# A change to a kernel

A Trainium2 kernel in raw Bass. Each change is traced through the code before it is run; then its result is given, and at the end why.

## The inputs

From the reference program:

~~~python
kernel_name = 'mk_seq_postln_d1_jaxref_r8_bf8921'
_drawn_inputs = setup_inputs
def setup_inputs(seed: int=0):
    np.random.seed(seed)
    _w = jnp.asarray
    def _L0_attn_setup():
        import jax, jax.numpy as jnp
        import numpy as np
        DIM = 128
        HEADS = 16
        DIM_HEAD = 64
        key = jax.random.key(seed)
        ks = jax.random.split(key, 6)
        inner = HEADS * DIM_HEAD
        s = lambda fan_in: 1.0 / np.sqrt(fan_in)
        return {'x': jax.random.normal(ks[0], (4, 512, DIM), dtype=jnp.float32), 'W_qkv': jax.random.normal(ks[1], (DIM, inner * 3), dtype=jnp.float32) * s(DIM), 'W_f': jax.random.normal(ks[2], (DIM_HEAD, DIM_HEAD), dtype=jnp.float32) * s(DIM_HEAD), 'b_f': jax.random.normal(ks[3], (DIM_HEAD,), dtype=jnp.float32) * 0.01, 'W_out': jax.random.normal(ks[4], (inner, DIM), dtype=jnp.float32) * s(inner), 'b_out': jax.random.normal(ks[5], (DIM,), dtype=jnp.float32) * 0.01}
    _L0_attn_in = _L0_attn_setup()
    def _L0_ffn_setup():
        import jax, jax.numpy as jnp
        import numpy as np
        NUM_EXPERTS = 8
        TOP_K = 2
        key = jax.random.key(seed)
        ks = jax.random.split(key, 6)
        B, S, D, F = (2, 256, 128, 512)
        E = NUM_EXPERTS
        sd = 1.0 / np.sqrt(D)
        sf = 1.0 / np.sqrt(F)
        return {'x': jax.random.normal(ks[0], (B, S, D), dtype=jnp.float32), 'gate_w': jax.random.normal(ks[1], (E, D), dtype=jnp.float32) * sd, 'w1': jax.random.uniform(ks[2], (F, E, D), dtype=jnp.float32, minval=-sd, maxval=sd), 'b1': jax.random.uniform(ks[3], (E, F), dtype=jnp.float32, minval=-sd, maxval=sd), 'w2': jax.random.uniform(ks[4], (D, E, F), dtype=jnp.float32, minval=-sf, maxval=sf), 'b2': jax.random.uniform(ks[5], (E, D), dtype=jnp.float32, minval=-sf, maxval=sf)}
    _L0_ffn_in = _L0_ffn_setup()
    _d = {'L0_attn_x': _L0_attn_in['x'], 'L0_attn_W_qkv': _L0_attn_in['W_qkv'], 'L0_attn_W_f': _L0_attn_in['W_f'], 'L0_attn_b_f': _L0_attn_in['b_f'], 'L0_attn_W_out': _L0_attn_in['W_out'], 'L0_attn_b_out': _L0_attn_in['b_out'], 'L0_ffn_gate_w': _L0_ffn_in['gate_w'], 'L0_ffn_w1': _L0_ffn_in['w1'], 'L0_ffn_b1': _L0_ffn_in['b1'], 'L0_ffn_w2': _L0_ffn_in['w2'], 'L0_ffn_b2': _L0_ffn_in['b2']}
    _x0 = _d['L0_attn_x']
    _d['L0_attn_x'] = jax.random.normal(jax.random.fold_in(jax.random.key(seed), 1), (8, 512, 128), dtype=_x0.dtype)
    del _x0
    return _d
def setup_inputs(seed=0):
    import zlib
    import numpy as np
    out = dict(_drawn_inputs(seed))
    spreads = {}
    factors = {'L0_attn_b_f': 8.0, 'L0_attn_b_out': 4.464, 'L0_ffn_b1': 7.025, 'L0_ffn_b2': 4.959}
    for name, (base, spread) in spreads.items():
        noise = np.random.default_rng([zlib.crc32(name.encode()), seed]).standard_normal(out[name].shape)
        drawn = base * np.exp(spread * noise) if base else spread * noise
        out[name] = jnp.asarray(drawn.astype(out[name].dtype))
    for name, factor in factors.items():
        out[name] = (out[name] * factor).astype(out[name].dtype)
    return out
~~~

## The kernel

This version passes the check below. Parts that the changes do not touch are left out, as marked.

~~~python
from contextlib import ExitStack
import numpy as np
import concourse.bass as bass
from concourse import mybir
ALU = mybir.AluOpType
ACT = mybir.ActivationFunctionType
AX_X = mybir.AxisListType.X
F32 = mybir.dt.float32
F32R = mybir.dt.float32r
BF16 = mybir.dt.bfloat16
I32 = mybir.dt.int32
U32 = mybir.dt.uint32
ds = bass.ds
P = 128
D = 128
B, S = 8, 512
N = B * S
TILES = S // P
H, DH = 16, 64
HD = H * DH
CH = HD // P
E, F = 8, 512
FC = F // P
TOPK = 2
PIECES = TILES * TOPK
BLK = 256
NBLK = (N * TOPK + E * (BLK - 1)) // BLK
REGION = N + BLK
SAFE = 6
EARLY = -(-(SAFE * S * TOPK - E * (BLK - 1)) // BLK)
LATE = NBLK - EARLY
ERAS = (4, SAFE, B - 1, B)
def whole(batches):
# ... lines 34 to 41 stand in the diff
XS_ROWS = E * REGION + BLK
NOWHERE = E * REGION
LN_EPS = 1e-5
NORM_EPS = 1e-6
RSQRT_SEED = float(0x5F3759DF)
SLOTS = 6
ROW_SLOTS = 10
KT_SLOTS = 4
W_ROW = 2 * F + FC + D
SPLIT_AT = {1: ((0, 2), (1, 5)), **{b: ((b, 3),) for b in range(2, B)}}
W_SLOTS = 8
_C = {}
_at = 0
for _name, _n in (("ident", P), ("tri", P), ("ones", P), ("mask", CH * 32), ("iota", E), ("dest", B * TILES * TOPK),
                  ("first", E), ("block", NBLK), ("step", 16), ("turn", len(ERAS) * E), ("take", 2), ("spread", HD)):
    _C[_name] = (_at, _at + _n)
    _at += _n
C_COLS = _at
QUAD = 32
def shape_constants():
    c = np.zeros((P, C_COLS), np.float32)
    def put(name, value):
        lo, hi = _C[name]
# ... lines 65 to 84 left out
def program(nc, x, xT, wqkvT, wf, bf, wout, bout, gwT, w12, consts, out):
    ctx = ExitStack()
    with ctx:
        def sb(name, shape, dt=F32):
            return ctx.enter_context(nc.sbuf_tensor(name, shape, dt))
        def pb(name, shape, dt=F32):
            return ctx.enter_context(nc.psum_tensor(name, shape, dt))
        def sem(name):
            return ctx.enter_context(nc.semaphore(name))
# ... lines 94 to 96 left out
        cst = sb("cst", [P, _C["spread"][0]])
        def con(name, rows=P):
            lo, hi = _C[name]
            return cst[0:rows, lo:hi]
# ... lines 101 to 123 left out
        bout_col = sb("bout_col", [P, 1])
        gw = sb("gw", [P, E])
        gwc = sb("gwc", [P, E])
        ones_b = sb("ones_b", [P, P], BF16)
        tri_b = sb("tri_b", [P, P], BF16)
        ksd = sb("ksd", [P, CH, QUAD])
        rn = sb("rn", [P, 2, S])
        r_hi, r_rest = sb("r_hi", [P, S], F32R), sb("r_rest", [P, S])
        spread = sb("spread", [P, CH, P], F32R)
# ... lines 133 to 145 left out
        rank = sb("rank", [P, TILES, E])
        picked = sb("picked", [P, TILES, TOPK, E])
        posf = sb("posf", [P, TILES, TOPK])
# ... lines 149 to 155 stand in the diff
        taken = sb("taken", [1, 1 + 2 * E])
        share = sb("share", [1, 2 * E])
        left = sb("left", [1, len(ERAS) * E])
        at_row = sb("at_row", [1, len(ERAS) * E])
        jump = sb("jump", [1, len(ERAS) * E])
        endi = sb("endi", [1, E], I32)
        past = [sb(f"past{i}", [1, LATE * len(ERAS) * E]) for i in range(2)]
        tab = sb("tab", [1, 3, NBLK])
        tabi = sb("tabi", [1, 2, NBLK], I32)
        wqkvT_sb = q_act[:, :, :].rearrange("p c s -> p (c s)")[:, 0:3 * HD].rearrange("p (c d) -> p c d", d=D)
# ... lines 166 to 172 left out
        hT = [q_space[:, v * FC * BLK:(v + 1) * FC * BLK].rearrange("p (c s) -> p c s", c=FC) for v in range(2)]
        yrow = [q_space[:, 2 * FC * BLK + 2 * u * D:2 * FC * BLK + 2 * (u + 1) * D].rearrange("p (c d) -> p c d", d=D) for u in range(SLOTS)]
        xrow = [space[:, 2 * u * ROW:2 * (u + 1) * ROW].rearrange("p (c d) -> p c d", d=ROW)
# ... lines 176 to 179 left out
        b2_bc = [w[:, None, 2 * F + FC:].broadcast_to([P, 2, D]) for w in w_raw]
        w2_all = x_raw[:, :, :].rearrange("p c d -> p (c d)")
        x1_space = x1[:, :, :].rearrange("p c d -> p (c d)")
        pair = [space[:, i * TILES * TOPK * D:(i + 1) * TILES * TOPK * D].rearrange("p (t k d) -> p t k d", k=TOPK, d=D)
                for space, i in ((x1_space, 0), (x1_space, 1), (x1_space, 2), (x1_space, 3), (qn_space, 0), (qn_space, 1), (vo, 0), (vo, 1))]
        psA = pb("psA", [P, 2, 1024])
        psG = pb("psG", [P, 2, 512])
# ... lines 187 to 190 left out
        psO_z = psO[:, :].rearrange("p (t d) -> p t d", d=D)
        psS_c = psS[:, TILES * E:(2 * TILES + 1) * E].rearrange("p (t e) -> p t e", e=E)
        psX2 = [psG[:, 0, 0:BLK], psO[:, 0:BLK]]
        psH = [psA[:, v, :].rearrange("p (c s) -> p c s", c=FC) for v in range(2)]
        psY2 = [bank[:, 0:2 * D].rearrange("p (t d) -> p t d", d=D) for bank in (psG[:, 1, :], psS)]
        def bank_of(n):
            return n % 2 if n >= PAIRED else 0
        def before(n):
            return n if n <= PAIRED else n - 1
        in_ident, in_bf, in_c, in_fold, in_x0, in_x, in_small = (
            sem(n) for n in ("in_ident", "in_bf", "in_c", "in_fold", "in_x0", "in_x", "in_small"))
        cleared, zero_ready, filled = (sem(n) for n in ("cleared", "zero_ready", "filled"))
        cast, fold_pe, fold_hi, fold_lo, mean_pe, gwc_ready = (
            sem(n) for n in ("cast", "fold_pe", "fold_hi", "fold_lo", "mean_pe", "gwc_ready"))
        xT_h, xT_l, x_h, x_l = (sem(n) for n in ("xT_h", "xT_l", "x_h", "x_l"))
        kT_pe, kT_done, kr_pe, k_h, k_l, q_pe, q_done, g_pe, g_done, m_pe, m_first, m_second = (
            sem(n) for n in ("kT_pe", "kT_done", "kr_pe", "k_h", "k_l", "q_pe", "q_done", "g_pe", "g_done", "m_pe", "m_first", "m_second"))
        ksum_done, ks_done, n_pe, n_step, qn_done, o_pe, zT_done = (
            sem(n) for n in ("ksum_done", "ks_done", "n_pe", "n_step", "qn_done", "o_pe", "zT_done"))
        z_pe, l_pe, c_pe, st_step, ln_step, x1_done, route, exp_done, table = (
            sem(n) for n in ("z_pe", "l_pe", "c_pe", "st_step", "ln_step", "x1_done", "route", "exp_done", "table"))
        e_x, e_w, e_out = ([sem(f"{n}{u}") for u in range(ROW_SLOTS)] for n in ("e_x", "e_w", "e_out"))
        e_T, e_Th, e_Tl, e_up, e_gelu, e_down, e_y0, e_y1, e_y = (
            sem(n) for n in ("e_T", "e_Th", "e_Tl", "e_up", "e_gelu", "e_down", "e_y0", "e_y1", "e_y"))
        in_w1 = [sem(f"in_w1_{i}") for i in range(2)]
        w1_h, w1_l = sem("w1_h"), sem("w1_l")
        w1_out = [sem(f"w1_out{i}") for i in range(2)]
        wb_in, w2_in = sem("wb_in"), sem("w2_in")
        in_xr0, in_fold_q, in_fold_v, tab_step = (sem(n) for n in ("in_xr0", "in_fold_q", "in_fold_v", "tab_step"))
        r_h, r_l, bc_pe, in_spread, spread_ready = (sem(n) for n in ("r_h", "r_l", "bc_pe", "in_spread", "spread_ready"))
        warmed, ends, padded, filled_rows = sem("warmed"), sem("ends"), sem("padded"), sem("filled_rows")
        scattered_2 = [sem(f"scattered_{i}") for i in range(2)]
        scattered_last, cleared_row = [sem(f"scattered{o}") for o in (B - 2, B - 1)], sem("cleared_row")
# ... lines 224 to 229 stand in the diff
            def __init__(self, eng, which, done):
                self.eng, self.which, self.n = eng, which, done
            def __call__(self, ins):
                ins.then_inc(self.which, 1)
                self.n = self.n + 1
            def wait(self):
                self.eng.wait_ge(self.which, self.n)
# ... lines 237 to 241 left out
        @block.sync
        def _(sp):
            wqkv_v = wqkvT.rearrange("(c p) d -> p c d", p=P)
# ... lines 245 to 250 stand in the diff
            wout_v = wout.rearrange("(c a p) n -> a p c n", a=2, p=DH)
            for a in range(2):
                sp.dma_start(woutd[DH * a:DH * a + DH, :, a, :], wout_v[a]).then_inc(in_fold_v, 16)
            sp.dma_start(x_raw[:, 0:TILES, :], x_v[:, 0:TILES, :]).then_inc(in_xr0, 16)
            sp.dma_start(spread_raw[:, :, :], consts[:, _C["spread"][0]:C_COLS].rearrange("p (c d) -> p c d", d=P)).then_inc(in_spread, 16)
            sp.dma_start(xT_raw[:, S:N], xT[:, S:]).then_inc(in_x, 16)
            sp.dma_start(x_raw[:, TILES:, :], x_v[:, TILES:, :]).then_inc(in_x, 16)
            sp.wait_ge(zero_ready, 2)
            sp.dma_start(xs[NOWHERE:NOWHERE + BLK, :].rearrange("(p f) c -> p f c", p=P), zeros[:, :, :]).then_inc(filled, 16)
            def load_w1(ex):
                sp.dma_start(w1_raw[ex % 2], w12[ex, :, 0:F]).then_inc(in_w1[ex % 2], 16)
            sp.dma_start(wb[:, :, 2 * F:2 * F + FC], w12[:, :, F:F + FC]).then_inc(wb_in, 16)
            sp.dma_start(wb[:, :, 2 * F + FC:], w12[:, :, F + FC + FC * D:]).then_inc(wb_in, 16)
# ... lines 264 to 272 left out
            sp.dma_start(w2_all.rearrange("p (e n) -> p e n", e=E), w12[:, :, F + FC:F + FC + FC * D].rearrange("e p n -> p e n")).then_inc(w2_in, 16)
# ... lines 274 to 277 left out
            def load_weights(n):
                expert = sp.value_load(tabi[0:1, 0, n:n + 1], min_val=0, max_val=E - 1)
                if n >= W_SLOTS:
                    sp.wait_ge(e_y, n - W_SLOTS + 1)
                sp.dma_start(w_raw[n % W_SLOTS], wb[ds(expert, 1), :, :].rearrange("a p n -> (a p) n")).then_inc(e_w[n % W_SLOTS], 16)
            def load_rows(n):
                first = sp.value_load(tabi[0:1, 1, n:n + 1], min_val=0, max_val=NOWHERE)
# ... lines 285 to 333 left out
        def _(pool):
# ... lines 335 to 347 left out
            low(xT_lo[:, :], xT_raw[:, 0:S], xT_hi[:, :]).then_inc(xT_l, 1)
            for b in range(B + 1):
# ... lines 350 to 357 left out
                        pool.wait_ge(o_pe, CH * (b - 1) + 4)
                    scatter(b - 2, range(TILES, PIECES))
                if b + 1 < B:
# ... lines 361 to 369 stand in the diff
                if 4 <= n < 4 + PIECES:
                    scatter(B - 1, (n - 4,))
                store(n)
        @block.tensor
        def _(pe):
            mm = pe.matmul
            def three(outp, a_hi, a_lo, b_hi, b_lo, start=True, stop=True):
                mm(outp, a_hi, b_hi, start=start, stop=False)
                mm(outp, a_hi, b_lo, start=False, stop=False)
                return mm(outp, a_lo, b_hi, start=False, stop=stop)
            pe.wait_ge(zero_ready, 1)
            for _ in range(10):
                mm(psS[:, 0:P], zeros[:, 0, 0:P], zeros[:, 0, 0:P], start=True, stop=True)
            pe.wait_ge(in_fold, 48)
            for c in range(CH):
                last = mm(psA[:, 1, c * P:(c + 1) * P], wqkvT_sb[:, CH + c, :], wfd[:, :], start=True, stop=True)
                if c % 4 == 3:
                    last.then_inc(fold_pe, 1)
            def fold_queries():
                pe.wait_ge(in_fold_q, 16)
                for c in range(CH):
                    last = mm(psG[:, c // 4, c % 4 * P:(c % 4 + 1) * P], wqkvT_sb[:, c, :], wfd[:, :], start=True, stop=True)
                last.then_inc(fold_pe, 1)
            def gate_mean():
                pe.wait_ge(in_c, 16)
                pe.wait_ge(in_small, 32)
                mm(psS[:, 0:E], con("ones"), gw[:, :], start=True, stop=True).then_inc(mean_pe, 1)
            def fold_values():
                pe.wait_ge(in_fold_v, 48)
                pe.wait_ge(cast, 6)
                for cc in range(CH):
# ... lines 401 to 404 left out
                    last = mm((psO, psS, psG[:, 0, :], psG[:, 1, :])[cc // 2][:, cc % 2 * 256:(cc % 2 + 1) * 256],
# ... lines 406 to 408 left out
            def logits(p):
                pe.wait_ge(zT_done, p + 1)
                pe.wait_ge(route, ROUTE_STEPS * p)
                for j in range(TILES):
                    last = mm(psS_l[:, j, :], zT[:, j * P:(j + 1) * P], gwc[:, :], start=True, stop=True)
                last.then_inc(l_pe, 1)
                for j in range(TILES):
                    last = pe.transpose(psO_z[:, j, :], zT[:, j * P:(j + 1) * P], con("ident"))
                last.then_inc(z_pe, 1)
            def ranks(o):
                pe.wait_ge(route, ROUTE_STEPS * o + HOT_AT)
                mm(psS_c[:, :, :], tri_b[:, :], hot_sum[:, :, :], start=True, stop=False)
                for j in range(TILES):
                    last = mm(psS_c[:, j + 1:, :], ones_b[:, :], hot_sum[:, j:j + 1, :].broadcast_to([P, TILES - j, E]),
                              start=False, stop=j == TILES - 1)
                last.then_inc(c_pe, 1)
            def attention(b):
                cur, prev = b < B, 1 <= b <= B
# ... lines 427 to 436 left out
                def turn_keys(c):
# ... lines 438 to 448 left out
                    for t in range(TILES):
                        at = slice(t * P, (t + 1) * P)
                        last = pe.transpose(bankA[2 + c % 2][:, at], kT[:, (CH * b + c) % KT_SLOTS, at], con("ident"))
# ... lines 452 to 478 left out
                def norms():
# ... lines 480 to 485 left out
                    for c in range(CH):
                        at = slice(c % 4 * QUAD, (c % 4 + 1) * QUAD)
                        last = mm(psG[at, 1, :], ksd[:, c, :], q_act[:, c, :], start=c < 4, stop=c >= 4, tile_position=(0, c % 4 * QUAD))
                    last.then_inc(n_pe, 1)
                def gram(h, tiles):
                    if tiles[0] == 0:
                        if h == 0:
                            pe.wait_ge(x_l, b + 1)
                            pe.wait_ge(k_l, CH * (b + 1))
                            if b == 0:
                                pe.wait_ge(fold_lo, 6)
                        else:
                            pe.wait_ge(n_step, N_STEPS * b + 1)
                    cols = slice(h * 512, (h + 1) * 512)
                    for t in tiles:
                        last = three(psG[:, h, :], x_hi[:, t, :], x_lo[:, t, :], k_hi[:, t, cols], k_lo[:, t, cols],
                                     start=t == 0, stop=t == TILES - 1)
                    if tiles[-1] == TILES - 1:
                        last.then_inc(g_pe, 1)
                def mix(half):
                    pe.wait_ge(g_done, 2 * b + half + 1)
                    for i in range(H // 2):
                        h, a = half * H // 2 + i, i % 2
                        last = mm(bankA[2 + half][a * DH:(a + 1) * DH, i // 2 * D:(i // 2 + 1) * D], gm[:, h * DH:(h + 1) * DH],
                                  vo[:, h * D:(h + 1) * D], start=True, stop=True, tile_position=(0, a * DH))
                    last.then_inc(m_pe, 1)
# ... lines 512 to 516 left out
                for c in range(CH):
# ... lines 518 to 527 left out
                    if prev and c:
                        output(c - 1)
                if prev:
                    output(CH - 1)
                if cur:
                    if b == 0:
                        fold_values()
                    for c in range(CH // 2):
                        queries(c)
                    if prev:
# ... lines 538 to 549 stand in the diff
                attention(b)
            def turn_rows(n):
                pe.wait_ge(e_x[n % ROW_SLOTS], 16 * (n // ROW_SLOTS) + 16)
# ... lines 553 to 556 left out
                for c in range(2):
                    last = pe.transpose(psX2[bank_of(n)][:, c * P:(c + 1) * P], xrow[n % ROW_SLOTS][:, c, 0:D], con("ident"))
                last.then_inc(e_T, 1)
# ... lines 560 to 565 left out
            def first_layer(n):
                v = n % 2
                u = n % W_SLOTS
                pe.wait_ge(e_Tl, n + 1)
                pe.wait_ge(e_w[u], 16 * (n // W_SLOTS) + 16)
                if n >= 2:
                    pe.wait_ge(e_gelu, FC * (n - 1))
                at = slice(v * BLK, (v + 1) * BLK)
                for c in range(FC):
                    three(psH[v][:, c, :], w1_slot[u][:, c * P:(c + 1) * P], w1_slot[u][:, F + c * P:F + (c + 1) * P],
                          xT_hi[:, at], xT_lo[:, at]).then_inc(e_up, 1)
            def second_layer(n, expert):
                v = n % 2
                pe.wait_ge(e_gelu, FC * (n + 1))
                if n >= 1:
                    pe.wait_ge(e_y0, before(n))
# ... lines 582 to 587 stand in the diff
                    turn_rows(n)
                if 1 <= n <= NBLK:
                    first_layer(n - 1)
                if n == 1:
                    logits(B - 1)
                if n >= 2:
                    second_layer(n - 2, expert)
                if 1 <= n <= NBLK:
                    expert = choose(n - 1)
# ... lines 597 to 599 left out
        def _(act):
            def hi(out_, in_, func=ACT.Copy, **kw):
                return act.activation(out_, in_, func, **kw)
            act.wait_ge(cleared, 1)
            for r in (0, DH):
                act.dma_start(wfd[r:r + DH, r:r + DH], wf).then_inc(in_fold, 16)
# ... lines 606 to 614 stand in the diff
            hi(xT_hi[:, :], xT_raw[:, 0:S]).then_inc(xT_h, 1)
            for i in range(2):
                act.wait_ge(fold_pe, i + 1)
                hi(wk_hi[:, i * 512:(i + 1) * 512], psA[:, 1, i * 512:(i + 1) * 512]).then_inc(fold_hi, 1)
# ... lines 619 to 622 left out
            def fill(o):
# ... lines 624 to 626 left out
                hi(rows_2[o % 2][:, :, :, 0:D], x1[:, o * TILES:(o + 1) * TILES, None, :].broadcast_to([P, TILES, TOPK, D]), scale=0.5).then_inc(filled_rows, 1)
            def first_norm(p):
                act.wait_ge(ln_step, LN_STEPS * (p + 1))
                for j in range(TILES):
                    act.activation(x1[:, p * TILES + j, :], psO_z[:, j, :], ACT.Identity,
                                   bias=ln[:, 3, j:j + 1], scale=ln[:, 1, j:j + 1]).then_inc(x1_done, 1)
            def attention(b):
                cur, prev = b < B, 1 <= b <= B
                p = b - 1
                def key(c):
# ... lines 637 to 641 left out
                    hi(kT[:, n % KT_SLOTS, :], bankA[c % 2], ACT.Relu, bias=bf_col[:, 0:1]).then_inc(kT_done, 1)
                def key_hi(c):
# ... lines 644 to 646 left out
                    hi(k_hi[:, :, c * P:(c + 1) * P], bankA[2 + c % 2].rearrange("p (t d) -> p t d", d=P)).then_inc(k_h, 1)
# ... lines 648 to 664 left out
                for c in range(CH):
# ... lines 666 to 669 left out
                    for ex, at in SPLIT_AT.get(b, ()):
                        if c == at:
# ... lines 672 to 674 left out
                            hi(w1_split[ex % 2][:, 0:F], w1_raw[ex % 2]).then_inc(w1_h, 1)
                    if b == 0 and c == 4:
                        act.wait_ge(fold_pe, 3)
                        hi(wq_hi[:, :], psG[:, :, :].rearrange("p a s -> p (a s)")).then_inc(fold_hi, 1)
# ... lines 679 to 683 left out
                if cur:
                    if prev:
                        first_norm(p)
                    if b + 1 < B:
# ... lines 688 to 690 left out
                        hi(xT_hi[:, :], xT_raw[:, (b + 1) * S:(b + 2) * S]).then_inc(xT_h, 1)
                    if prev:
                        exponents(p)
                    for h in range(2):
                        act.wait_ge(g_pe, 2 * b + h + 1)
                        if h == 0:
                            act.wait_ge(m_pe, 2 * b)
# ... lines 698 to 707 stand in the diff
            for b in range(B + 1):
# ... lines 709 to 715 stand in the diff
                    act.activation(pair[g][:, t, 1, :], pair[g][:, t, 0, :], ACT.Identity,
                                   bias=ln[:, 3, i:i + 1], scale=ln[:, 1, i:i + 1]).then_inc(f_norm, 1)
                act.wait_ge(f_norm, TILES * g + some)
                act.dma_start(out_v[:, g * TILES:g * TILES + some, :], pair[g][:, 0:some, 1, :]).then_inc(f_out[g], 16)
            def gelu(n):
                v, u = n % 2, n % W_SLOTS
                act.wait_ge(e_w[u], 16 * (n // W_SLOTS) + 16)
                for c in range(FC):
                    act.wait_ge(e_up, FC * n + c // 2 * 2 + 2)
                    if c == 0 and n >= 2:
                        act.wait_ge(e_down, n - 1)
                    act.activation(hT[v][:, c, :], psH[v][:, c, :], ACT.Gelu_apprx_tanh,
                                   bias=w_raw[u][:, 2 * F + c:2 * F + c + 1]).then_inc(e_gelu, 1)
            for n in range(NBLK + 1):
                if n < NBLK:
                    act.wait_ge(e_T, n + 1)
                    if n >= 2:
                        act.wait_ge(e_up, FC * (n - 1))
                    v = n % 2
                    hi(xT_hi[:, v * BLK:(v + 1) * BLK], psX2[bank_of(n)], scale=2.0).then_inc(e_Th, 1)
# ... lines 736 to 747 left out
        def _(dve):
            def lo(out_, full_, hi_):
                return dve.tensor_tensor(out_, full_, hi_.bitcast(F32), ALU.subtract)
            def norm_steps(step, cols):
                v, y, t, nb = (ln[:, i, cols] for i in range(4))
                step(dve.tensor_scalar(v, mv[:, cols, 1], LN_EPS, None, ALU.add))
                step.wait()
                step(dve.tensor_scalar(y.bitcast(I32), v.bitcast(I32), -0.5, RSQRT_SEED, ALU.mult, ALU.add))
                for _ in range(3):
                    step.wait()
                    step(dve.tensor_tensor(t, y, y, ALU.mult))
                    step.wait()
                    step(dve.scalar_tensor_tensor(t, t, -0.5, v, ALU.mult, ALU.mult))
                    step.wait()
                    step(dve.scalar_tensor_tensor(y, t, 1.5, y, ALU.add, ALU.mult))
                step.wait()
                step(dve.scalar_tensor_tensor(nb, mv[:, cols, 0], -1.0, y, ALU.mult, ALU.mult))
            dve.memset(zeros[:, :, :], 0.0).then_inc(zero_ready, 1)
            dve.wait_ge(zero_ready, 1)
            dve.memset(zeros[:, :, D:D + 1].bitcast(I32), 65535).then_inc(zero_ready, 1)
            for rows_ in rows_2:
                dve.memset(rows_[:, :, :, :], 0.0).then_inc(cast, 1)
            dve.memset(hot_sum[:, :, :], 0.0).then_inc(cast, 1)
            for t_ in (*run, *run_e, taken, jump):
                dve.memset(t_[:, :], 0.0).then_inc(cleared_row, 1)
            dve.wait_ge(cleared_row, 6)
            for i in range(2):
# ... lines 775 to 795 stand in the diff
                    old, new = pair[i % 2], pair[(i + 1) % 2]
                    tb(dve.tensor_tensor(new[:, 16:16 + n], old[:, 16:16 + n], old[:, 16 - by:16 - by + n], ALU.add))
                    tb.wait()
                return pair[len(shifts) % 2]
            def place_blocks(cum, n):
                eras = n // E
                tb(dve.scalar_tensor_tensor(at_row[:, 0:n].rearrange("p (a e) -> p a e", e=E), at_row[:, 0:n].rearrange("p (a e) -> p a e", e=E),
                                            float(BLK), first_[:, None, :].broadcast_to([1, eras, E]), ALU.mult, ALU.add))
                tb.wait()
                tb(dve.tensor_tensor(jump[:, 0:n - 1], at_row[:, 1:n], at_row[:, 0:n - 1], ALU.subtract))
                if eras > 2:
                    tb(dve.tensor_scalar(jump[:, n - 1:n], at_row[:, n - 1:n], -1.0, float(NOWHERE), ALU.mult, ALU.add))
            def gone(cum, n, k):
# ... lines 809 to 811 left out
                tb.wait()
            def summed(to, by, n, k):
                table_, scaled = (past[i][:, 0:n * k].rearrange("p (n k) -> p n k", k=k) for i in range(2))
                tb(dve.tensor_tensor(scaled, table_, by[:, None, 0:k].broadcast_to([1, n, k]), ALU.mult))
                tb.wait()
                tb(dve.tensor_reduce(tab[:, to, 0:n], scaled, AX_X, ALU.add))
                tb.wait()
            def write_table(lo_, n):
                tb(dve.scalar_tensor_tensor(tab[:, 2, 0:n], con("block", 1)[:, 0:n], float(BLK), tab[:, 1, 0:n], ALU.mult, ALU.add))
                tb.wait()
                dve.tensor_copy(tabi[:, 0, lo_:lo_ + n], tab[:, 0, 0:n]).then_inc(table, 1)
                dve.tensor_scalar(tabi[:, 1, lo_:lo_ + n], tab[:, 2, 0:n], at_row[:, 0:1], float(NOWHERE), ALU.add, ALU.min).then_inc(table, 1)
            def early_table(part):
                A, cum = run_e[0], run_e[0]
                if part == 0:
                    tb.wait()
                    tb(dve.tensor_scalar(hist[:, 0, :], hist[:, 2, :], -float(BLK - 1), None, ALU.add))
                    count(0, 3)
                    tb(dve.tensor_tensor(A[:, 16:16 + E], upto[:, 0, :], upto[:, 1, :], ALU.min))
                    tb.wait()
                    tb(dve.tensor_tensor(A[:, 16 + E:16 + 2 * E], upto[:, 0, :], A[:, 16:16 + E], ALU.subtract))
                if part == 1:
                    tb.wait()
                    running(run_e, 2 * E, (1, 2, 4, 8))
                if part == 2:
                    tb(dve.tensor_scalar(at_row[:, 0:E], cum[:, 15:15 + E], -1.0, None, ALU.mult))
                    tb(dve.tensor_tensor(at_row[:, E:2 * E], upto[:, 1, :], cum[:, 15 + E:15 + 2 * E], ALU.subtract))
                    gone(cum, EARLY, 2 * E)
                    place_blocks(cum, 2 * E)
                if part == 3:
                    summed(0, con("turn", 1), EARLY, 2 * E)
                if part == 4:
                    summed(1, jump, EARLY, 2 * E)
                    write_table(0, EARLY)
# ... lines 846 to 873 left out
            class Router:
# ... lines 875 to 885 left out
                def mark(self):
                    step = self.step
                    step.wait()
                    step(dve.tensor_copy(topf[:, :, :], topi[:, :, 0:TOPK]))
                    step.wait()
                    step(dve.tensor_tensor(hot[:, :, :, :].rearrange("p t k e -> p (t k) e"),
                                           con("iota")[:, None, :].broadcast_to([P, TILES * TOPK, E]),
                                           topf[:, :, :].rearrange("p t k -> p (t k)")[:, :, None].broadcast_to([P, TILES * TOPK, E]),
                                           ALU.is_equal))
                    step.wait()
                    step(dve.tensor_tensor(hot_sum[:, 0:TILES, :], hot[:, :, 0, :], hot[:, :, 1, :], ALU.add))
                def weigh(self):
                    step, o = self.step, self.o
                    dve.wait_ge(exp_done, o + 1)
                    step(dve.tensor_reduce(den[:, 0, :], tope[:, :, :], AX_X, ALU.add))
                    step.wait()
                    step(dve.reciprocal(den[:, 1, :], den[:, 0, :]))
                    step.wait()
                    if o >= 2:
                        dve.wait_ge(scattered_2[o % 2], 16 * TILES * TOPK * (o // 2))
                    step(dve.tensor_tensor(rows_2[o % 2][:, :, :, D + 1], tope[:, :, 0:TOPK],
                                           den[:, 1, :][:, :, None].broadcast_to([P, TILES, TOPK]), ALU.mult))
                    step(dve.tensor_copy(rows_2[o % 2][:, :, :, D].bitcast(I32),
                                         con("dest")[:, o * TILES * TOPK:(o + 1) * TILES * TOPK].rearrange("p (t k) -> p t k", k=TOPK)))
                def place(self):
                    step, o = self.step, self.o
                    dve.wait_ge(c_pe, o + 1)
                    step(dve.tensor_tensor(rank[:, :, :], psS_c[:, 0:TILES, :], base[:, None, :].broadcast_to([P, TILES, E]), ALU.add))
                    step.wait()
                    step(dve.tensor_tensor(base[:, :], base[:, :], psS_c[:, TILES, :], ALU.add))
                    step(dve.tensor_tensor(picked[:, :, :, :], hot[:, :, :, :],
                                           rank[:, :, None, :].broadcast_to([P, TILES, TOPK, E]), ALU.mult))
                    step.wait()
                    step(dve.tensor_reduce(posf[:, :, :], picked[:, :, :, :], AX_X, ALU.add))
                    step.wait()
                    step(dve.tensor_copy(pos_2[o % 2][:, :, :], posf[:, :, :]))
                    if o + 1 in ERAS:
                        remember(1 + ERAS.index(o + 1))
            def means(p):
                dve.wait_ge(z_pe, p + 1)
                st = Steps(dve, st_step, ST_STEPS * p)
# ... lines 927 to 931 left out
                st.wait()
            def scale_logits(p):
                norm_steps(Steps(dve, ln_step, LN_STEPS * p), slice(0, TILES))
                dve.wait_ge(ln_step, LN_STEPS * (p + 1))
                dve.wait_ge(l_pe, p + 1)
                dve.tensor_tensor(logit[:, :, :], psS_l, ln[:, 1, 0:TILES][:, :, None].broadcast_to([P, TILES, E]),
                                  ALU.mult).then_inc(route, 1)
# ... lines 939 to 945 stand in the diff
                        dve.wait_ge(o_pe, CH * p + c - 3)
                    dve.tensor_tensor(qn[:, c % 4, :], q_act[:, c, :], psG[:, c % 2, :], ALU.mult).then_inc(qn_done, 1)
                def key_lo(c):
                    dve.wait_ge(k_h, CH * b + c + 1)
                    at = slice(c * P, (c + 1) * P)
                    lo(k_lo[:, :, at], bankA[2 + c % 2].rearrange("p (t d) -> p t d", d=P), k_hi[:, :, at]).then_inc(k_l, 1)
                def column_sums(i):
                    n = CH * b + 2 * i
                    dve.wait_ge(kT_done, n + 2)
# ... lines 955 to 977 stand in the diff
                        dve.scalar_tensor_tensor(gwc[:, :], psS[:, 0:E], -1.0 / D, gw[:, :], ALU.mult, ALU.add).then_inc(gwc_ready, 1)
                        dve.wait_ge(fold_hi, 3)
                        lo(wq_lo[:, :], psG[:, :, :].rearrange("p a s -> p (a s)"), wq_hi[:, :]).then_inc(fold_lo, 1)
                if cur:
                    key_lo(CH - 1)
                if b == 0:
# ... lines 984 to 987 left out
                    dve.tensor_copy(spread[:, :, :], spread_raw[:, :, :]).then_inc(spread_ready, 1)
                if prev:
                    dve.wait_ge(o_pe, CH * b)
                    dve.scalar_tensor_tensor(zT[:, :], psO[:, :], bout_col[:, 0:1], xT_raw[:, p * S:(p + 1) * S],
                                             ALU.add, ALU.add).then_inc(zT_done, 1)
                if cur:
                    dve.wait_ge(ksum_done, CH // 2 * (b + 1))
# ... lines 995 to 1020 stand in the diff
                u, r = n % SLOTS, n % ROW_SLOTS
                dve.wait_ge(e_down, n + 1)
                if n >= SLOTS:
                    dve.wait_ge(e_out[(n - SLOTS) % ROW_SLOTS], 32 * ((n - SLOTS) // ROW_SLOTS + 1))
                dve.tensor_tensor(yrow[u][:, :, :], psY2[bank_of(n)], b2_bc[n % W_SLOTS], ALU.add).then_inc(e_y0, 1)
                dve.wait_ge(e_y0, n + 1)
# ... lines 1027 to 1032 stand in the diff
                dve.tensor_tensor(pair[g][:, at, 0, :], pair[g][:, at, 0, :], pair[g][:, at, 1, :], ALU.add).then_inc(f_sum, 1)
                dve.wait_ge(f_sum, g + 1 + (tiles[0] > 0))
                st = Steps(dve, f_stats, 2 * (g * TILES + tiles[0]))
                for t in tiles:
                    st(dve.bn_stats(stats[:, g * TILES + t, :], pair[g][:, t, 0, :]))
                wait_alone(dve, st.which, st.n)
                for t in tiles:
# ... lines 1040 to 1054 stand in the diff
                if n == 2:
                    last_router.pick()
                if n == 3:
                    last_router.mark()
                if n == 4:
                    last_router.weigh()
                if n == 5:
                    last_router.place()
                    last_router.step.wait()
# ... lines 1064 to 1078 stand in the diff
                                  ALU.mult, ALU.add).then_inc(f_norm_dve, 1)
def kernel(L0_attn_x, L0_attn_W_qkv, L0_attn_W_f, L0_attn_b_f, L0_attn_W_out, L0_attn_b_out,
           L0_ffn_gate_w, L0_ffn_w1, L0_ffn_b1, L0_ffn_w2, L0_ffn_b2):
# ... lines 1082 to 1085 left out
    x = np.asarray(L0_attn_x).reshape(N, D)
    w1 = np.transpose(np.asarray(L0_ffn_w1), (1, 2, 0))
    b1 = np.transpose(np.asarray(L0_ffn_b1).reshape(E, FC, P), (0, 2, 1))
    w2 = np.transpose(np.asarray(L0_ffn_w2).reshape(D, E, FC, P), (1, 3, 2, 0)).reshape(E, P, FC * D)
    b2 = np.broadcast_to(np.asarray(L0_ffn_b2)[:, None, :], (E, P, D))
# ... lines 1091 to 1102 left out
~~~

## The check

Each version is built for the chip and then run in the instruction-level simulator with its race detector on. The run must end, and the outputs must be finite and agree with the reference within bounds. A version can fail by a data race, a semaphore race, a deadlock, NaN or inf, wrong values, a read of memory that it has not written, or a refusal by the build. The simulator fills memory that was never written with NaN and refuses most reads of bytes that still belong to an earlier tile.

## Change 1, to the kernel above

~~~diff
--- before.py
+++ after.py
@@ -34,8 +34,8 @@
     return (batches * S * TOPK + E * (BLK - 1)) // BLK
 NEEDS = [max(EARLY + E, whole(4)) if g < 4 else whole(6) if g < 6 else whole(g + 1) for g in range(B)]
 FETCH = {30: 0, 31: 1, 33: 2, 34: 3, 37: 4, 38: 5}
-STAT_AT = {30: 0, 32: 1, 34: 2, 36: 3, 38: 4, 39: 5, 40: 6}
-CHAIN_AT = {37: ((0, 4),), 40: ((4, 6), (6, 7))}
+STAT_AT = {30: (0,), 32: (1,), 34: (2,), 36: (3,), 38: (4,), 40: (5, 6)}
+CHAIN_AT = {37: (0, 4), 40: (4, 7)}
 NORM_AT = {38: 0}
 PAIRED = 8
 ROW = D + 4
@@ -149,7 +149,7 @@
         pos_2 = [sb(f"pos{i}", [P, TILES, TOPK], I32) for i in range(2)]
         base = sb("base", [P, E])
         hist = sb("hist", [1, 5, E])
-        full = sb("full", [1, 3 * E, 16])
+        whole_i = sb("whole_i", [1, 5, E], I32)
         upto = sb("upto", [1, 5, E])
         run = [sb(f"run{i}", [1, 16 + len(ERAS) * E]) for i in range(2)]
         run_e = [sb(f"run_e{i}", [1, 16 + 2 * E]) for i in range(2)]
@@ -224,6 +224,7 @@
         f_in, f_out = ([sem(f"{n}{g}") for g in range(B)] for n in ("f_in", "f_out"))
         f_sum, f_stats, f_ln, f_norm, f_norm_dve = (sem(n) for n in ("f_sum", "f_stats", "f_ln", "f_norm", "f_norm_dve"))
         f_last = [sem(f"f_last{h}") for h in range(2)]
+        e_half = sem("e_half")
         N_STEPS, LN_STEPS, ST_STEPS, ROUTE_STEPS = 3, 12, 2 * TILES, 22
         TOP_AT, HOT_AT = 10, 13
         class Steps:
@@ -245,6 +246,9 @@
             sp.dma_start(wqkvT_sb[:, CH:2 * CH, :], wqkv_v[:, CH:2 * CH, :]).then_inc(in_fold, 16)
             sp.dma_start(xT_raw[:, 0:S], xT[:, 0:S]).then_inc(in_x0, 16)
             sp.dma_start(wqkvT_sb[:, 0:CH, :], wqkv_v[:, 0:CH, :]).then_inc(in_fold_q, 16)
+            sp.dma_start(cst[:, P:], consts[:, P:_C["spread"][0]]).then_inc(in_c, 16)
+            sp.dma_start(gw[:, :], gwT).then_inc(in_small, 16)
+            sp.dma_start(bout_col[:, :], bout.rearrange("(d a) -> d a", a=1)).then_inc(in_small, 16)
             x_v = x.rearrange("(t p) d -> p t d", p=P)
             sp.dma_start(wqkvT_sb[:, 2 * CH:, :], wqkv_v[:, 2 * CH:, :]).then_inc(in_fold_v, 16)
             sp.wait_ge(cleared, 2)
@@ -361,9 +365,9 @@
                     pool.wait_ge(xT_h, b + 2)
                     low(xT_lo[:, :], xT_raw[:, (b + 1) * S:(b + 2) * S], xT_hi[:, :]).then_inc(xT_l, 1)
             def store(n):
-                pool.wait_ge(e_y, n + 1)
                 u, r = n % SLOTS, n % ROW_SLOTS
                 for c in range(2):
+                    pool.wait_ge((e_y1, e_y)[c], n + 1)
                     pool.indirect_dma_start(ys, bass.IndirectOffsetOnAxis(ap=xrow[r][:, c, D:D + 1].bitcast(I32), axis=0),
                                             yrow[u][:, c, :], None, bounds_check=TOPK * N - 1, oob_is_err=False).then_inc(e_out[r], 16)
             for n in range(NBLK):
@@ -538,12 +542,14 @@
                         logits(p)
                     for c in range(CH // 2, CH):
                         queries(c)
-                    gram(0, (0, 1))
+                    ahead = (0, 1) if b < B - 1 else (0,)
+                    gram(0, ahead)
                     norms()
-                    gram(0, (2, 3))
+                    gram(0, range(len(ahead), TILES))
+                    gram(1, (0, 1))
                     if prev:
                         ranks(p)
-                    gram(1, (0, 1, 2, 3))
+                    gram(1, (2, 3))
                     mix(0)
                     mix(1)
             for b in range(B + 1):
@@ -582,6 +588,8 @@
                 for t in range(2):
                     for c in range(FC):
                         last = mm(psY2[bank_of(n)][:, t, :], hT[v][:, c, t * P:(t + 1) * P], w2_all[:, ds(expert * (FC * D) + c * D, D)], start=c == 0, stop=c == FC - 1)
+                    if n == NBLK - 1 and t == 0:
+                        last.then_inc(e_half, 1)
                 last.then_inc(e_down, 1)
             for n in range(NBLK + 2):
                 if n < NBLK:
@@ -606,9 +614,6 @@
             for r in (0, DH):
                 act.dma_start(bf_col[r:r + DH, :], bf.rearrange("(d a) -> d a", a=1)).then_inc(in_bf, 16)
             act.dma_start(cst[:, 0:P], consts[:, 0:P]).then_inc(in_ident, 16)
-            act.dma_start(cst[:, P:], consts[:, P:_C["spread"][0]]).then_inc(in_c, 16)
-            act.dma_start(gw[:, :], gwT).then_inc(in_small, 16)
-            act.dma_start(bout_col[:, :], bout.rearrange("(d a) -> d a", a=1)).then_inc(in_small, 16)
             act.wait_ge(zero_ready, 1)
             act.activation(warm[:, 0:1], zeros[:, 0, 0:1], ACT.Copy).then_inc(warmed, 1)
             act.wait_ge(in_x0, 16)
@@ -698,10 +703,12 @@
                         hi(gm[:, h * 512:(h + 1) * 512], psG[:, h, :]).then_inc(g_done, 1)
                         if h == 0 and prev:
                             fill(p)
-                    act.wait_ge(n_step, N_STEPS * (b + 1))
                     act.wait_ge(r_l, b)
-                    hi(r_hi[:, :], rn[:, 1, :]).then_inc(r_h, 1)
-                    hi(r_rest[:, :], rn[:, 1, :], scale=con("take")[:, 1:2]).then_inc(r_h, 1)
+                    for h in range(2):
+                        half = slice(h * S // 2, (h + 1) * S // 2)
+                        act.wait_ge(n_step, N_STEPS * b + 2 + h)
+                        hi(r_hi[:, half], rn[:, 1, half]).then_inc(r_h, 1)
+                        hi(r_rest[:, half], rn[:, 1, half], scale=con("take")[:, 1:2]).then_inc(r_h, 1)
                     act.wait_ge(m_pe, 2 * b + 1)
                     act.wait_ge(o_pe, CH * b)
                     hi(mixed[:, 0:CH // 2, :], bankA[2].rearrange("p (c d) -> p c d", d=D)).then_inc(m_first, 1)
@@ -709,7 +716,7 @@
                 attention(b)
             act.activation(warm[:, 1:2], zeros[:, 0, 0:1], ACT.Gelu_apprx_tanh).then_inc(warmed, 1)
             def last_norm(g):
-                act.wait_ge(f_ln, LN_STEPS * (1 if g < 4 else 2 if g < 6 else g - 3))
+                act.wait_ge(f_ln, LN_STEPS * (1 if g < 4 else 2 if g < B - 1 else 3))
                 some = TILES if g < B - 1 else 2
                 for t in range(some):
                     i = g * TILES + t
@@ -775,21 +782,18 @@
                 dve.wait_ge(fold_hi, i + 1)
                 at_ = slice(i * 512, (i + 1) * 512)
                 lo(wk_lo[:, at_], psA[:, 1, at_], wk_hi[:, at_]).then_inc(fold_lo, 1)
-            dve.wait_ge(in_c, 16)
-            dve.wait_ge(in_ident, 16)
-            dve.tensor_copy(ones_b[:, :], con("ones")).then_inc(cast, 1)
-            dve.tensor_copy(tri_b[:, :], con("tri")).then_inc(cast, 1)
-            dve.tensor_copy(base[:, :], con("first")).then_inc(cast, 1)
             first_ = con("first", 1)
             tb = Steps(dve, tab_step, 0)
             def remember(i):
                 tb(dve.tensor_tensor(hist[:, i, :], base[0:1, :], first_, ALU.subtract))
             def count(lo_, n):
                 tb.wait()
-                tb(dve.tensor_tensor(full[:, 0:n * E, :], hist[:, lo_:lo_ + n, :].rearrange("p r e -> p (r e)")[:, :, None].broadcast_to([1, n * E, 16]),
-                                     con("step", 1)[:, None, :].broadcast_to([1, n * E, 16]), ALU.is_gt))
+                rows_ = slice(lo_, lo_ + n)
+                tb(dve.tensor_scalar(whole_i[:, rows_, :], hist[:, rows_, :], float(BLK - 1), None, ALU.add))
                 tb.wait()
-                tb(dve.tensor_reduce(upto[:, lo_:lo_ + n, :].rearrange("p r e -> p (r e)"), full[:, 0:n * E, :], AX_X, ALU.add))
+                tb(dve.tensor_scalar(whole_i[:, rows_, :], whole_i[:, rows_, :], 8, None, ALU.logical_shift_right))
+                tb.wait()
+                tb(dve.tensor_copy(upto[:, rows_, :], whole_i[:, rows_, :]))
                 tb.wait()
             def running(pair, n, shifts):
                 for i, by in enumerate(shifts):
@@ -939,7 +943,7 @@
             def attention(b):
                 cur, prev = b < B, 1 <= b <= B
                 p = b - 1
-                router = Router(p)
+                router = routers[p] if cur and prev else None
                 def normalise(c):
                     dve.wait_ge(bc_pe, CH * p + c + 1)
                     if c >= 4:
@@ -955,23 +959,35 @@
                     if i == 0:
                         dve.wait_ge(ks_done, b)
                     dve.tensor_reduce(ksum[:, 2 * i:2 * i + 2], kT[:, n % KT_SLOTS:n % KT_SLOTS + 2, :], AX_X, ALU.add).then_inc(ksum_done, 1)
-                def mixed_second():
+                def mixed_second(b):
                     dve.wait_ge(m_pe, 2 * b + 2)
                     dve.wait_ge(o_pe, CH * b)
                     dve.tensor_copy(mixed[:, CH // 2:, :], bankA[3].rearrange("p (c d) -> p c d", d=D)).then_inc(m_second, 1)
                 for c in range(CH):
                     if prev:
                         normalise(c)
+                    if b == B and c == 2:
+                        mixed_second(B - 1)
+                    if b == B and c == 3:
+                        routers[B - 2].weigh()
+                    if b == B and c == 5:
+                        routers[B - 2].place()
                     if cur and c:
                         key_lo(c - 1)
                     if cur and c % 2:
                         column_sums(c // 2)
-                    if b == B - 1 and 1 <= c <= 5:
-                        early_table(c - 1)
+                    if b == B - 1 and c % 2 == 0:
+                        early_table(c // 2)
                     for ex, at in SPLIT_AT.get(b, ()):
                         if c == at + 1:
                             dve.wait_ge(w1_h, ex + 1)
                             lo(w1_split[ex % 2][:, F:], w1_raw[ex % 2], w1_split[ex % 2][:, 0:F]).then_inc(w1_l, 1)
+                    if b == 0 and c == 4:
+                        dve.wait_ge(in_c, 16)
+                        dve.wait_ge(in_ident, 16)
+                        dve.tensor_copy(ones_b[:, :], con("ones")).then_inc(cast, 1)
+                        dve.tensor_copy(tri_b[:, :], con("tri")).then_inc(cast, 1)
+                        dve.tensor_copy(base[:, :], con("first")).then_inc(cast, 1)
                     if b == 0 and c == 6:
                         dve.wait_ge(mean_pe, 1)
                         dve.wait_ge(in_small, 32)
@@ -995,26 +1011,31 @@
                     dve.wait_ge(n_pe, b)
                     dve.tensor_tensor(ksd[:, :, :], con("mask").rearrange("p (c h) -> p c h", h=QUAD),
                                       ksum[:, :, None].broadcast_to([P, CH, QUAD]), ALU.mult).then_inc(ks_done, 1)
+                if b == B - 1:
+                    early_table(4)
                 if cur and prev:
                     means(p)
                     scale_logits(p)
                     router.pick()
-                    router.mark()
                 if cur:
                     dve.wait_ge(n_pe, b + 1)
                     ns = Steps(dve, n_step, N_STEPS * b)
                     ns(dve.tensor_scalar(rn[:, 0, :], psG[:, 1, :], NORM_EPS, None, ALU.add))
+                    if prev:
+                        router.mark()
                     ns.wait()
                     for h in range(2):
                         half = slice(h * S // 2, (h + 1) * S // 2)
                         ns(dve.reciprocal(rn[:, 1, half], rn[:, 0, half]))
-                    if prev:
+                    if 1 <= b < B - 1:
                         router.weigh()
                         router.place()
-                    dve.wait_ge(r_h, 2 * b + 2)
+                    dve.wait_ge(r_h, 4 * (b + 1))
                     dve.scalar_tensor_tensor(r_hl[:, :], r_hi[:, :].bitcast(F32), con("take")[:, 0:1], r_rest[:, :],
                                              ALU.mult, ALU.add).then_inc(r_l, 1)
-                    mixed_second()
+                    if b < B - 1:
+                        mixed_second(b)
+            routers = [Router(o) for o in range(B)]
             for b in range(B + 1):
                 attention(b)
             def result(n):
@@ -1027,6 +1048,15 @@
                 for c in range(2):
                     dve.scalar_tensor_tensor(yrow[u][:, c, :], yrow[u][:, c, :], xrow[r][:, c, D + 1:D + 2], xrow[r][:, c, 0:D],
                                              ALU.mult, ALU.add).then_inc((e_y1, e_y)[c], 1)
+            def last_result(c):
+                n = NBLK - 1
+                u, r = n % SLOTS, n % ROW_SLOTS
+                dve.wait_ge((e_half, e_down)[c], (1, n + 1)[c])
+                dve.wait_ge(e_out[(n - SLOTS) % ROW_SLOTS], 32 * ((n - SLOTS) // ROW_SLOTS + 1))
+                dve.tensor_tensor(yrow[u][:, c, :], psY2[bank_of(n)][:, c, :], b2_bc[n % W_SLOTS][:, c, :], ALU.add).then_inc(e_y0, 1)
+                dve.wait_ge(e_y0, n + 1 + c)
+                dve.scalar_tensor_tensor(yrow[u][:, c, :], yrow[u][:, c, :], xrow[r][:, c, D + 1:D + 2], xrow[r][:, c, 0:D],
+                                         ALU.mult, ALU.add).then_inc((e_y1, e_y)[c], 1)
             def last_means(g, tiles, arrived):
                 dve.wait_ge(arrived, 16)
                 at = slice(tiles[0], tiles[-1] + 1)
@@ -1040,15 +1070,18 @@
                     st(dve.bn_aggr(mv[:, g * TILES + t, :], stats[:, g * TILES + t, :]))
                 st.wait()
             def last_chain(lo_, hi_):
-                norm_steps(Steps(dve, f_ln, LN_STEPS * (0 if lo_ < 4 else 1 if lo_ < 6 else lo_ - 4)), slice(lo_ * TILES, hi_ * TILES))
-            last_router = Router(B - 1)
+                norm_steps(Steps(dve, f_ln, LN_STEPS * (0 if lo_ < 4 else 1 if lo_ < B - 1 else 2)), slice(lo_ * TILES, hi_ * TILES))
+            last_router = routers[B - 1]
             for n in range(NBLK + 2):
                 if n < NBLK:
                     at = slice(n % 2 * BLK, (n % 2 + 1) * BLK)
                     dve.wait_ge(e_Th, n + 1)
                     dve.scalar_tensor_tensor(xT_lo[:, at], psX2[bank_of(n)], 2.0, xT_hi[:, at].bitcast(F32), ALU.mult, ALU.subtract).then_inc(e_Tl, 1)
-                if n >= 2:
+                if 2 <= n <= NBLK:
                     result(n - 2)
+                if n == NBLK + 1:
+                    for c in range(2):
+                        last_result(c)
                 if n == 1:
                     means(B - 1)
                     scale_logits(B - 1)
@@ -1064,15 +1097,14 @@
                     dve.tensor_copy(endi[:, :], base[0:1, :]).then_inc(ends, 1)
                 if 6 <= n < 11:
                     late_table(n - 6)
-                if n in STAT_AT:
-                    last_means(STAT_AT[n], range(TILES), f_in[STAT_AT[n]])
+                for g in STAT_AT.get(n, ()):
+                    last_means(g, range(TILES), f_in[g])
                 if n in CHAIN_AT:
-                    for groups in CHAIN_AT[n]:
-                        last_chain(*groups)
+                    last_chain(*CHAIN_AT[n])
             for h in range(2):
                 last_means(B - 1, range(2 * h, 2 * h + 2), f_last[h])
             last_chain(B - 1, B)
-            dve.wait_ge(f_ln, LN_STEPS * 4)
+            dve.wait_ge(f_ln, LN_STEPS * 3)
             for t in range(2, TILES):
                 i = (B - 1) * TILES + t
                 dve.tensor_scalar(pair[B - 1][:, t, 1, :], pair[B - 1][:, t, 0, :], ln[:, 1, i:i + 1], ln[:, 3, i:i + 1],
~~~

### Trace

1. The hunks, in order.
   - `STAT_AT`/`CHAIN_AT`: groups 5 and 6 both get statistics at n=40, and one chain covers (4,7).
   - `full` gives way to `whole_i` [1,5,E] I32; semaphore `e_half` is new.
   - The `cst`, `gw` and `bout_col` loads move from the ACT queue to SP.
   - `store` waits on `e_y1` or `e_y` per half.
   - PE splits the grams differently (psG) and moves `ranks`.
   - `second_layer` increments `e_half` after t=0 of the last block.
   - ACT makes `r_hi`/`r_rest` in halves, so `r_h` rises 4 per batch.
   - `last_norm` and `last_chain` are renumbered.
   - The DVE copies of `ones_b`, `tri_b` and `base` move to b=0, c=4.
   - `count` uses an integer shift.
   - Routers become persistent; `mark`, `weigh`, `place`, `mixed_second` and `early_table` move.
   - `last_result` replaces `result` for block NBLK-1.

2. Constants. NBLK = (4096*2 + 8*255)//256 = 10232//256 = 39. The DVE loop runs n = 0..40. `result(n-2)` for 2..39 covers blocks 0..37; n=40 runs `last_result` on block 38. All 39 blocks are covered once.

3. Final norms. Does `f_ln` still count correctly? Chains: (0,4) from 0, (4,7) from 12, (7,8) from 24. `last_norm` waits 12 for g<4, 24 for g<7, and 36 for g=7; DVE waits `LN_STEPS * 3` = 36. `f_stats` starts at 2*(g*4), and each group adds 8, with groups in order 0..6. The chain at 40 follows statistics 4 (n=38), 5 and 6 (n=40). The numbering agrees.

4. Moved loads. `in_c` reaches 16 from one DMA, and `in_small` 32 from two. They precede `sp.wait_ge(cleared, 2)`, so nothing holds them. DVE waits `in_c` and `in_ident` at b=0, c=4, before the first `con("mask")` read, which comes at the end of b=0. ACT reads `con("take")` only after `n_step`, which DVE raises later than that wait. `bout_col` follows the `in_small` wait at c=6. Covered.

5. `cast`. Two `rows_2` memsets plus `hot_sum` give 3, and the moved copies give 6. PE waits `cast` 6 in `fold_values`, after its CH loop of b=0. DVE reaches c=4 needing only the key pipeline, which PE issues before `fold_values`. No cycle shows in the printed lines.

6. `count`. Old result: the number of steps below `hist`, a ceiling in blocks of 256. New: (hist+255)>>8. For row 0, `hist[2]-255` plus 255 is hist[2] ≥ 0, so no negative number reaches the shift. Values stay far below 2^24. The Trainium skill's page on DVE scalar operands states that in raw-bit mode an immediate is a raw 32-bit pattern, and shifts are exact on the lane; the integer 8 then shifts by 8. Each step is followed by `tb.wait()`. `whole_i` is written before each read, under that name. How the builder encodes the 8 is not printed.

7. Early table. At b=7, c=0,2,4,6 run parts 0..3, and part 4 follows the loop. Rows `hist[1]` and `hist[2]` come from `place` of o=3 and o=5, at b=4 and b=6, both before. `remember(3)` for o=6 now lands at b=8, c=5, still before `late_table` at n=6. Holds.

8. `r_h`. Batch b adds four: two per half. DVE waits 4*(b+1): 4 at b=0, 16 at b=3, 32 at b=7. The halves wait `n_step` 3b+2 and 3b+3, the counts after each reciprocal. `act.wait_ge(r_l, b)` precedes both, keeping the old `r_hi` read finished. Holds.

9. Grams. `gram(1,(0,1))` waits `n_step` 3b+1, raised by the `rn[:,0,:]` read of psG[:,1,:]; DVE issues that before `mark`. `ranks` needs `mark`, which needs nothing from the second half of the gram. For b=7, `gram(0,(0,))` then range(1,4) starts at t=0 and stops at t=3. No cycle and no lost start flag.

10. Router B-2. `mark` happens at b=7; `weigh` and `place` at b=8, c=3 and 5. Does psS survive? With `cur` false at b=8, neither `logits` nor `ranks` runs; `logits(7)` waits `route` 22*7, which `place(6)` completes. `mixed_second(7)` at c=2 precedes `normalise(4)`, the first that needs an output's completion. The PE waits on `m_second` stand in omitted lines; as printed, two semaphores serve the two halves separately. The PE write of banks 2 and 3 by `first_layer(1)` needs `e_Tl`, later on DVE. Nothing fails here.

11. `store`. Half c=0 waits `e_y1` ≥ n+1, half c=1 waits `e_y` ≥ n+1; each is incremented once per block by the DVE instruction writing that half. Both DMAs add to `e_out[r]`, and its consumers wait for 32. Ordered.

12. `last_result` counts. `e_y0` after blocks 0..37 is 38; the two halves raise it to 39 and 40, and the waits `n + 1 + c` are 39 and 40. They match.

13. `e_half`. The producer is
   `mm(psY2[bank_of(n)][:, t, :], ...)` with `if n == NBLK - 1 and t == 0: last.then_inc(e_half, 1)`.
   n=38, so `bank_of` is 38%2 = 0, and `psY2[0]` is `psG[:, 1, :]`, columns 0:256, viewed as two tiles of 128. psG is [P,2,512] fp32, so psG[:,1,:] is exactly one 2 KiB bank. Half t=0 is bytes 0..511 and t=1 is bytes 512..1023 of the same bank, on all 128 partitions.

14. What follows the increment? PE goes straight on to t=1: four matmuls into columns 128:256, with no wait between. DVE, released by `wait_ge(e_half, 1)`, runs
   `dve.tensor_tensor(yrow[u][:, c, :], psY2[bank_of(n)][:, c, :], ...)`
   on columns 0:128. Could something else delay DVE until `e_down`? Its other wait is on `e_out` of block 32, an old store. The `e_down` wait comes only with c=1, after the c=0 read is issued. So nothing orders the c=0 read against the t=1 writes.

15. Does disjointness of columns excuse it? The Trainium skill's PSUM page says TensorE writing and VectorE reading one bank and quadrant together raise `PSUM_COLLISION`, disjoint columns included, and that the guard must be by bank. Elsewhere the kernel keeps to this: `gelu` waits `FC * n + c // 2 * 2 + 2`, rounding up to a full bank of two 256-column chunks. Before the change, the read waited for `e_down`, which followed both halves. The change removes that order for block 38.

16. Forecast. The step counts, integer shift, router moves and renumbered chains hold on the printed lines. The c=0 read of psG bank 1 against the t=1 matmuls is unordered and meets on the same bank and quadrants. The expected first failure is a PSUM bank conflict, near the end of the run.

Verdict before the run: it fails with a data race (chance of passing: 10 in 100).

### Result

The version failed with a data race.

~~~text
PsumBankConflict: PSUM bank conflict (core 0): DVE READ(psG) and the earlier PE WRITE(psG) both use PSUM bank 5, partitions 0-31, and nothing orders them: the earlier instruction is PE instruction #2149 and engine DVE is only synchronized with PE instructions through #2145.
Prior Instruction I-6264 :  PE Matmult out=[dt.float32@psG_set+640:[[1024, 128], [1, 128]]] in=[dt.float32@x_raw_set:R[PE_tmp_6258][[4096, 128], [1, 128]], dt.float32@q_act_set+896:[[4096, 128], [1, 128]]] start_tensor_calc=False stop_tensor_calc=True tile_size=(128, 128) tile_position=(0, 0)  update:S[e_down]++1
Current Instruction I-9333 : DVE TensorTensor wait:S[e_out2]>=128 out=[dt.float32@q_act_set+2560:[[4096, 128], [1, 128]]] in=[dt.float32@psG_set+512:[[1024, 128], [1, 128]], dt.float32@w_more_set+1028:[[2312, 128], [1, 128]]] op=AluOpType.add  update:S[e_y0]++1
~~~

## Trying a fix

Steps 13 to 15 found this fault: PE #2149 writes `psG+640`, half t=1, while DVE reads `psG+512` in bank 5, ordered only through #2145, t=0's last matmul. A repair needs separate banks for the halves; `psO`, idle since block 37's `e_Tl`, keeps the early read.

~~~diff
--- before.py
+++ after.py
@@ -588,5 +588,6 @@
                 for t in range(2):
                     for c in range(FC):
-                        last = mm(psY2[bank_of(n)][:, t, :], hT[v][:, c, t * P:(t + 1) * P], w2_all[:, ds(expert * (FC * D) + c * D, D)], start=c == 0, stop=c == FC - 1)
+                        y_bank = psO_z if n == NBLK - 1 and t == 1 else psY2[bank_of(n)]
+                        last = mm(y_bank[:, t, :], hT[v][:, c, t * P:(t + 1) * P], w2_all[:, ds(expert * (FC * D) + c * D, D)], start=c == 0, stop=c == FC - 1)
                     if n == NBLK - 1 and t == 0:
                         last.then_inc(e_half, 1)
@@ -1054,5 +1055,5 @@
                 dve.wait_ge((e_half, e_down)[c], (1, n + 1)[c])
                 dve.wait_ge(e_out[(n - SLOTS) % ROW_SLOTS], 32 * ((n - SLOTS) // ROW_SLOTS + 1))
-                dve.tensor_tensor(yrow[u][:, c, :], psY2[bank_of(n)][:, c, :], b2_bc[n % W_SLOTS][:, c, :], ALU.add).then_inc(e_y0, 1)
+                dve.tensor_tensor(yrow[u][:, c, :], (psY2[bank_of(n)], psO_z)[c][:, c, :], b2_bc[n % W_SLOTS][:, c, :], ALU.add).then_inc(e_y0, 1)
                 dve.wait_ge(e_y0, n + 1 + c)
                 dve.scalar_tensor_tensor(yrow[u][:, c, :], yrow[u][:, c, :], xrow[r][:, c, D + 1:D + 2], xrow[r][:, c, 0:D],
~~~

Half 1 now goes to `psO`, so the DVE read of half 0 shares no bank with it. `first_layer(37)` waited for `e_Tl` 38, after the ACT and DVE reads of block 37's transposes there; block 38 transposes into `psG[:, 0]`. The half-1 read follows `e_down`. No count or allocation changes. The risk is a left-out use of `psO`, or a fault in the final statistics that the stop hid; both look small. Chance of passing: 87 in 100.

The patched version passed the check.

The run confirms the patch in the simulator; it was not run on a chip. It cures the fault: half 1 of block 38 has its own bank, and the early read of half 0 stays, with no added wait. "A repair needs separate banks for the halves" says too much, since a read after `e_down` would also be ordered, at the loss of that overlap. The other hunks passed together, and none was tested alone.

## Why change 1 failed

The rule that decides the case is on the Trainium skill's PSUM page and in the message: accesses are kept apart by bank and quadrant, so disjoint columns do not help. Before the change, `result` read after `e_down`, behind both halves. On a chip an overlap would be harmful: the page reports `PSUM_COLLISION` and wrong data for colliding reads.

The trace in hindsight. The forecast was right, by the right cause. Steps 13 to 15 decided it, and they hold. Step 14's old store is block 32: 32 mod 10 = 2, and 32*(32//10+1) = 128, as the wait in the message has it. The patched version keeps the other hunks, and its pass shows no fault in the simulator from the shift by 8 of step 6 or the moved `mixed_second` of step 10. Step 10 rested partly on omitted PE waits, and step 6 on the builder's encoding.

To carry over. Where a change signals a consumer after part of a PSUM result, check whether the producer's remaining matmuls write the same bank and quadrant; disjoint columns in one bank give no protection.
